# A change to a kernel

A Trainium2 kernel in raw Bass. Each change is traced through the code before it is run; then its result is given, and at the end why.

## The inputs

From the reference program:

~~~python
kernel_name = 'mk_decoder_preln_d1_seqx_r4_a8ff14'
~~~

The reference program's inputs, by name, type and shape:

~~~text
x: float32 [8, 512, 256]
ctx_1024: float32 [8, 512, 256]
L0_attn_Wqkv: float32 [256, 768]
L0_attn_bqkv: float32 [768]
L0_attn_Wln: float32 [256, 256]
L0_attn_bln: float32 [256]
L0_xattn_Wq: float32 [1024, 256]
L0_xattn_bq: float32 [1024]
L0_xattn_Wk: float32 [1024, 256]
L0_xattn_bk: float32 [1024]
L0_xattn_Wv: float32 [1024, 256]
L0_xattn_bv: float32 [1024]
L0_xattn_Wo: float32 [256, 1024]
L0_xattn_bo: float32 [256]
L0_ffn_router_w: float32 [256, 16]
L0_ffn_router_b: float32 [16]
L0_ffn_w1: float32 [16, 256, 512]
L0_ffn_b1: float32 [16, 512]
L0_ffn_w2: float32 [16, 512, 256]
L0_ffn_b2: float32 [16, 256]
~~~

## The kernel

This version passes the check below. Parts that the changes do not touch are left out, as marked.

~~~python
from contextlib import ExitStack
import numpy as np
import concourse.bass as bass
from concourse import mybir
F32 = mybir.dt.float32
F32R = mybir.dt.float32r
BF16 = mybir.dt.bfloat16
I32 = mybir.dt.int32
ACT = mybir.ActivationFunctionType
ALU = mybir.AluOpType
AX = mybir.AxisListType
P = 128
B, S, D = 8, 512, 256
N_TILES = S // P
KC = D // P
H, HD = 16, 64
INNER = H * HD
PAIRS = H // 2
E, TOPK, FF = 16, 4, 512
FC = FF // P
TOKENS = B * S
ALL_TILES = TOKENS // P
ROWS = 256
RT = ROWS // P
REGION = TOKENS + ROWS
MOE_TILES = (TOKENS * TOPK + E * (ROWS - 1)) // ROWS
SURE_BATCHES = B - 2
FULL_AT_LEAST = -(-(SURE_BATCHES * S * TOPK - E * (ROWS - 1)) // ROWS)
SURE_TILES = 24
assert SURE_TILES <= FULL_AT_LEAST
LATE_TILES = MOE_TILES - SURE_TILES
WE = KC * FF
ID, GATE = D, D + 1
PAY = D + 1 + E
PAD_STEP = PAY - D
GATE_AT = (0, 32, 64)
NY, NT = 3, 5
ADD_STEP = 16 * RT
ADDS_FROM = 16 * N_TILES * TOPK * ((B - 1) // NY)
LN_EPS, EPS_SUM, EPS_NORM = 1e-5, 1e-7, 1e-12
NEG = -1e30
class Signal:
    def __init__(self, nc, stack, name, events, step=1):
        self.sem = stack.enter_context(nc.semaphore(name))
        self.order = list(events)
        self.value = {event: (i + 1) * step for i, event in enumerate(self.order)}
        self.given, self.step = 0, step
    def go_on(self, events):
        self.value |= {event: (len(self.order) + i + 1) * self.step for i, event in enumerate(events)}
        self.order += events
        return self
    def of(self, event):
        assert self.order[self.given] == event, (self.sem, self.order[self.given], event)
        self.given += 1
        return self.sem
class Waits:
    def __init__(self, engine):
        self.engine, self.passed = engine, {}
    def wait_ge(self, signal, event, when=True):
        if when and self.passed.get(id(signal), 0) < signal.value[event]:
            self.engine.wait_ge(signal.sem, signal.value[event])
            self.passed[id(signal)] = signal.value[event]
class Phase:
    def __init__(self, nc, stack, sems, name):
        self.nc, self.stack, self.sems, self.name = nc, stack, sems, name
    def sb(self, name, shape, dtype=F32):
        return self.stack.enter_context(self.nc.sbuf_tensor(f"{self.name}_{name}", shape, dtype))
    def bank(self, name):
        return self.stack.enter_context(self.nc.psum_tensor(f"{self.name}_{name}", [P, 512], F32))
    def banks(self, name, n):
        return self.stack.enter_context(self.nc.psum_tensor(f"{self.name}_{name}", [P, n, 512], F32))
    def counts(self, name, events):
        return Signal(self.nc, self.sems, f"{self.name}_{name}", events)
    def landed(self, name, events):
        return Signal(self.nc, self.sems, f"{self.name}_{name}", events, 16)
class Ahead:
    def __init__(self, nc, stack, cT0, xT0):
        sb = lambda name, shape, dtype=F32: stack.enter_context(nc.sbuf_tensor(f"ahead_{name}", shape, dtype))
# ... lines 79 to 91 left out
class Kept:
    def __init__(self, nc, stack, ahead):
        sb = lambda name, shape, dtype=F32: stack.enter_context(nc.sbuf_tensor(f"kept_{name}", shape, dtype))
        self.xn3 = sb("xn3", [P, N_TILES, PAY])
        self.rows_i = [sb(f"rows{i}", [P, N_TILES, TOPK], I32) for i in range(2)]
        self.x_in = [sb(f"x{i}", [P, RT, PAY]) for i in range(2)]
        self.used, self.warm = sb("used", [P, E]), sb("warm", [P, 1])
        self.b1 = [sb(f"b1_{i}", [P, FC]) for i in range(2)]
        bits, wide = ahead.bits[:].rearrange("p a b -> p (a b)").bitcast(F32), RT * (PAY - D)
        self.b1T, self.scr = bits[:, 0:E * FC], bits[:, 2 * P:2 * P + 6 * E].rearrange("p (i e) -> p i e", e=E)
        self.tail = [bits[:, E * FC + i * wide:E * FC + (i + 1) * wide].rearrange("p (a c) -> p a c", a=RT) for i in range(NT)]
class Tables:
    def __init__(self, sb, scr):
        self.scr, self.scr_i, self.of_tile = scr, sb("scr_i", [P, E], I32), sb("of_tile", [P, 7])
    @staticmethod
    def of_part(part):
        return ["one", "up", "tiles_i", "tiles", *(("less",) if part else ()), "cum", "hit", "owner", "hit_tiles", "before",
                *(("some", "first", "behind", "here", "used", "owner_some") if part else ()), "row",
                *(("row_used",) if part else ()), ("meets", 1), ("meets", 2), *(("row_on",) if part else ()), "row_up", "row_at",
                *(("row_past", "row_some") if part else ("limit", "part_first", "part")),
                "owner_out", "row_out", ("landed", 1), ("landed", 2)]
    def count_tiles(self, dve, w, done, part, kept, count):
        one, tiles, cum = (self.scr[:, i, :] for i in range(3))
# ... lines 115 to 120 left out
        w.wait_ge(done, "tiles_i")
        dve.tensor_copy(tiles, self.scr_i[:]).then_inc(done.of("tiles"), 1)
        w.wait_ge(done, "tiles")
        if part == 1:
            dve.tensor_tensor(tiles, tiles, kept.used[:], op=sub).then_inc(done.of("less"), 1)
            w.wait_ge(done, "less")
        dve.tensor_tensor_scan(cum, one, tiles, 0.0, mult, add).then_inc(done.of("cum"), 1)
    def find_owners(self, dve, w, done, part, number, kept):
        one, tiles, cum, hit = (self.scr[:, i, :] for i in range(4))
        owner, before, row, some, meets_1, meets_2, used = (self.of_tile[:, i:i + 1] for i in range(7))
# ... lines 131 to 134 left out
        dve.tensor_reduce(owner, hit, AX.X, add).then_inc(done.of("owner"), 1)
        dve.tensor_tensor(tiles, hit, tiles, op=mult).then_inc(done.of("hit_tiles"), 1)
        w.wait_ge(done, "hit_tiles")
        dve.tensor_reduce(before, tiles, AX.X, add).then_inc(done.of("before"), 1)
        if part == 1:
            behind, here = (self.scr[:, i, :] for i in (4, 5))
# ... lines 141 to 150 left out
        owner, before, row, some, meets_1, meets_2, used = (self.of_tile[:, i:i + 1] for i in range(7))
# ... lines 152 to 177 left out
    def transpose(self, pe, w, done, bank, ident):
        w.wait_ge(done, done.order[-5])
        for i, column in enumerate((0, 2, 4, 5)):
            m = pe.transpose(bank[0:1, i * P:(i + 1) * P], self.of_tile[:, column:column + 1], ident[:])
        return m
    def give_out(self, dve, done, part, bank, ahead, routing):
        first, n = (0, SURE_TILES) if part == 0 else (SURE_TILES, LATE_TILES)
        dve.tensor_copy(routing["owner"][:, first:first + n], bank[0:1, 0:n]).then_inc(done.of("owner_out"), 1)
        dve.tensor_copy(routing["first_row"][:, first:first + n], bank[0:1, P:P + n]).then_inc(done.of("row_out"), 1)
        for back in (1, 2):
            skip = back if part == 0 else 0
            dve.tensor_tensor(routing["landed"][back - 1][:, first + skip:first + n], bank[0:1, (1 + back) * P + skip:(1 + back) * P + n],
                              ahead.landed_before[:, first + skip - back:first + n - back], op=ALU.add
                              ).then_inc(done.of(("landed", back)), 1)
def split3(a, b):
    (ah, al), (bh, bl) = a, b
    return ((al, bh), (ah, bl), (ah, bh))
def f32(ap):
    return ap.bitcast(F32)
def row_of(vector, n):
    return vector.rearrange("(a n) -> a n", a=1).broadcast_to([P, n])
def over_tiles(row, tiles):
    return row.rearrange("p (a c) -> p a c", a=1).broadcast_to([P, tiles, row.shape[1]])
def over_columns(ap, n):
    return ap.rearrange("p (t a) -> p t a", a=1).broadcast_to([P, ap.shape[1], n])
def first_attention(nc, sems, d, x1_dram, W, ahead, routing):
    with ExitStack() as stack:
        p = Phase(nc, stack, sems, "a1")
        sb, signal, landed = p.sb, p.counts, p.landed
# ... lines 207 to 234 left out
        T = [p.bank(f"T{i}") for i in range(2)]
        work = [p.bank(f"work{i}") for i in range(4)]
        KV, NB = p.bank("KV"), p.bank("NB")
# ... lines 238 to 240 left out
        tiles = [(b, t) for b in batches for t in range(N_TILES)]
# ... lines 242 to 322 left out
            def turn(key):
                i = turn_at[key]
                w.wait_ge(work_ev, turns[i - 4] if i >= 4 else None, i >= 4)
                return bank_of(key)
            def transpose_x(b):
                w.wait_ge(x_norm, b)
                for c in range(KC):
                    w.wait_ge(sqT_hi, (b - 2, c), b >= 2)
                    w.wait_ge(sqT_lo, (b - 2, c), b >= 2)
                    w.wait_ge(xT_lo, (b - 1, c), b == 1)
                    for t in range(N_TILES):
                        m = pe.transpose(T[c][:, t * P:(t + 1) * P], xn[:, t, c * P:(c + 1) * P], ident[:])
                    m.then_inc(xT_pe.of((b, c)), 1)
# ... lines 336 to 431 left out
        def scalar(act):
            w = Waits(act)
            def transpose_x(b):
                w.wait_ge(work_pe, ("vv", b - 1, N_TILES - 1) if b >= 1 else None, b >= 1)
                for c in range(KC):
                    w.wait_ge(xT_pe, (b, c))
                    act.activation(xT[0][:, c, :], T[c][:], ACT.Copy).then_inc(xT_hi.of((b, c)), 1)
            def square(b, u):
                w.wait_ge(sqT_pe, (b - 2, KC - 1), b >= 2)
# ... lines 441 to 451 left out
            def split_v(b, u):
                ts = slice(2 * u, 2 * u + 2)
                w.wait_ge(work_ev, ("vv", b, 2 * u + 1))
                w.wait_ge(kv_pe, b - 2, b >= 2)
                act.activation(v[b % 2][0][:, ts, :], vv[:, ts, 0:D], ACT.Copy).then_inc(v_hi.of((b, u)), 1)
            def split_k(b, u):
                ts = slice(2 * u, 2 * u + 2)
                w.wait_ge(k2_ev, (b, u))
                w.wait_ge(kv_pe, b - 1, b >= 1)
                act.activation(k2s[0][:, ts, :], k2[:, ts, :], ACT.Copy).then_inc(k2_hi.of((b, u)), 1)
            def fourth(b, u):
                ts = slice(2 * u, 2 * u + 2)
                w.wait_ge(k2_ev, (b, u))
                w.wait_ge(nb_pe, b - 1, b >= 1)
                act.activation(k4[:, ts, :], k2[:, ts, :], ACT.Square).then_inc(k4_ev.of((b, u)), 1)
# ... lines 467 to 474 left out
            for c in range(KC):
                for j in range(2):
                    js = slice(j * D, (j + 1) * D)
                    act.activation(Wall[0][:, c, js], stage[:, c, js], ACT.Identity, bias=w_mean[:, c, j:j + 1])
            act.activation(Wall[0][:, :, 512:768], stage[:, :, 512:768], ACT.Copy).then_inc(w_hi.of("qkv"), 1)
            w.wait_ge(wln_in, "in")
            act.activation(Wln[0][:], wln32, ACT.Copy).then_inc(w_hi.of("wln"), 1)
            w.wait_ge(wvT_in, "in")
            act.activation(WvT[0][:], wvT32, ACT.Copy).then_inc(w_hi.of("wvT"), 1)
            w.wait_ge(bvT_in, "in")
            act.activation(bvB[0], over_columns(bvT[:], P), ACT.Copy).then_inc(w_hi.of("bvB"), 1)
            transpose_x(0)
            for b in range(B + 1):
# ... lines 488 to 495 left out
                if done >= 0:
                    w.wait_ge(work_pe, ("y", done - 1, 1) if done >= 1 else None, done >= 1)
                    for c in range(KC):
                        w.wait_ge(sqT_pe, (done, c))
                        act.activation(sqT[0][:, c, :], T[c][:], ACT.Copy).then_inc(sqT_hi.of((done, c)), 1)
                    w.wait_ge(kv_pe, done)
                    act.activation(kvT[0][:], KV[:].rearrange("p (k n) -> p k n", k=KC), ACT.Copy
# ... lines 503 to 506 left out
                if k is not None:
                    name, c = chunks[k]
                    w.wait_ge(chunk_loaded, k)
                    w.wait_ge(chunk_scaled, k, name == "WqT")
                    act.activation(W[name][0][:, c, :], chunk_in, ACT.Copy).then_inc(chunk_hi.of(k), 1)
                if b == len(chunks) + 1:
                    w.wait_ge(ctx_in, 0)
                    act.activation(ahead.cT0[0][:], ahead.ctx32[:], ACT.Copy).then_inc(ctx_hi.of(0), 1)
                if b < B:
                    fourth(b, 0)
# ... lines 517 to 532 left out
            def find_mean(b):
                w.wait_ge(x_loaded[b % 3] if b < B else x1_back, b % B)
                w.wait_ge(x_norm, b - 1, b >= 1)
                for t in range(N_TILES):
                    i = dve.bn_stats(stats[:, t, :], x_of(b)[:, t, :])
                i.then_inc(x_stats.of(b), 1)
                w.wait_ge(x_stats, b)
                for t in range(N_TILES):
                    i = dve.bn_aggr(mv[:, t, :], stats[:, t, :])
                i.then_inc(x_mv.of(b), 1)
                w.wait_ge(x_mv, b)
                dve.tensor_scalar(rstd[:], mv[:, :, 1], LN_EPS, None, add).then_inc(x_var.of(b), 1)
            def normalise(b):
                w.wait_ge(x_rstd, b)
                w.wait_ge(xT_pe, (b - 1, KC - 1), b >= 1)
                for t in range(N_TILES):
                    i = dve.tensor_scalar(xn[:, t, :], x_of(b)[:, t, :], mv[:, t, 0:1], rstd[:, t:t + 1], sub, mult)
                i.then_inc(x_norm.of(b), 1)
            def transpose_x(b):
                w.wait_ge(work_pe, ("vv", b - 1, N_TILES - 1) if b >= 1 else None, b >= 1)
                for c in range(KC):
                    w.wait_ge(xT_hi, (b, c))
                    dve.tensor_tensor(xT[1][:, c, :], T[c][:], f32(xT[0][:, c, :]), op=sub).then_inc(xT_lo.of((b, c)), 1)
            def take_qk(b, t):
                w.wait_ge(b_mean_of, "centered")
                w.wait_ge(squared, (b - 1, t, "q4") if b >= 1 else None, b >= 1)
                w.wait_ge(work_pe, ("qk", b, t))
                dve.tensor_tensor(qk[:, t, :], bank_of(("qk", b, t))[:], bias[:, 0:512], op=add
                                  ).then_inc(work_ev.of(("qk", b, t)), 1)
            def take_vv(b, t):
                w.wait_ge(vl_bias, "sum")
                w.wait_ge(v_hi, (b - 1, t // 2), b >= 1)
                w.wait_ge(v_lo, (b - 1, t // 2), b >= 1)
                w.wait_ge(xb_ev, (b - 1, t // 2), b >= 1)
                w.wait_ge(work_pe, ("vv", b, t))
                dve.tensor_tensor(vv[:, t, :], bank_of(("vv", b, t))[:], bias[:, 512:1024], op=add
                                  ).then_inc(work_ev.of(("vv", b, t)), 1)
# ... lines 570 to 583 left out
            def split_k(b, u):
                ts = slice(2 * u, 2 * u + 2)
                w.wait_ge(kv_pe, b - 1, b >= 1)
                w.wait_ge(k2_hi, (b, u))
                dve.tensor_tensor(k2s[1][:, ts, :], k2[:, ts, :], f32(k2s[0][:, ts, :]), op=sub).then_inc(k2_lo.of((b, u)), 1)
            def weigh_q(b):
                r, aq = s4[b % 2], s2[b % 2][:, :, 0]
                w.wait_ge(s4_root, b)
                w.wait_ge(s2_inv, (b, 1))
                dve.tensor_tensor(r[:], r[:], aq, op=mult).then_inc(s4_a.of(b), 1)
                w.wait_ge(s4_a, b)
                dve.tensor_scalar(r[:], r[:], EPS_NORM, float(S) ** 0.5, ALU.max, mult).then_inc(s4_b.of(b), 1)
                w.wait_ge(s4_b, b)
                dve.reciprocal(r[:], r[:]).then_inc(s4_c.of(b), 1)
                w.wait_ge(s4_c, b)
                w.wait_ge(work_ev, ("y", b - 1, 1) if b >= 1 else None, b >= 1)
                dve.tensor_tensor(qf[:], r[:], aq, op=mult).then_inc(qf_ev.of(b), 1)
            def take_y(b, u):
                w.wait_ge(xb_ev, (b, u))
                w.wait_ge(qf_ev, b)
                w.wait_ge(x1_stored[b % 2], b - 2, b >= 2)
                w.wait_ge(work_pe, ("y", b, u))
                for t in (2 * u, 2 * u + 1):
                    i = dve.scalar_tensor_tensor(x1[b % 2][:, t, :], bank_of(("y", b, u))[:, (t % 2) * D:(t % 2 + 1) * D],
                                                 qf[:, t:t + 1], x_in[b % 3][:, t, :], op0=mult, op1=add)
                i.then_inc(work_ev.of(("y", b, u)), 1)
            def get_b2_ready():
                w.wait_ge(b2_in, len(GATE_AT) - 1)
                dve.tensor_copy(b2_hi[:], b2[:]).then_inc(b2_ready.of("cast"), 1)
                w.wait_ge(b2_ready, "cast")
                hi_rows, lo_rows = slice(0, GATE_AT[2]), slice(GATE_AT[2], P)
                dve.tensor_copy(ahead.b2s[hi_rows, :], b2[hi_rows]).then_inc(b2_ready.of("hi"), 1)
                dve.tensor_tensor(ahead.b2s[lo_rows, :], b2[lo_rows], f32(b2_hi[lo_rows]), op=sub).then_inc(b2_ready.of("lo"), 1)
            def repeat_halves():
                w.wait_ge(mask_set, "maskb")
                for odd in range(2):
                    for half_ in range(2):
                        mine, theirs = slice(HD * odd, HD * odd + HD), slice(HD * half_, HD * half_ + HD)
                        dve.tensor_copy(ahead.ident_of[mine, half_, :], identb[theirs])
                        i = dve.tensor_copy(ahead.mask_of[mine, half_, :], maskb[theirs])
                i.then_inc(halves_set.of(0), 1)
                w.wait_ge(small_in, "rb")
                dve.tensor_scalar(ahead.bqT[:], ahead.bqT[:], HD ** -0.5, None, mult).then_inc(bq_scaled.of(0), 1)
# ... lines 627 to 730 left out
            def find_mean(b):
                w.wait_ge(x_var, b)
                pool.tensor_tensor(rstd[:], rstd[:], power[:], op=ALU.pow).then_inc(x_rstd.of(b), 1)
            def add_x(b, u):
                ts = slice(2 * u, 2 * u + 2)
                w.wait_ge(v_hi, (b, u))
                w.wait_ge(kv_pe, b - 2, b >= 2)
                pool.tensor_tensor(v[b % 2][1][:, ts, :], vv[:, ts, 0:D], f32(v[b % 2][0][:, ts, :]), op=ALU.subtract
                                   ).then_inc(v_lo.of((b, u)), 1)
                w.wait_ge(x_loaded[b % 3], b)
                w.wait_ge(x_norm, b)
                pool.tensor_tensor(x_in[b % 3][:, ts, :], vv[:, ts, D:512], x_in[b % 3][:, ts, :], op=ALU.add
                                   ).then_inc(xb_ev.of((b, u)), 1)
# ... lines 744 to 807 left out
BLOCKS = (3, 2, 1)
ROWS_OF = {3: (3,), 2: (2,), 1: (1, 0)}
PROB_AT = {3: 0, 2: 512, 1: 896, 0: 1152}
SCORE_COL = {3: 0, 2: 0, 1: 0, 0: 256}
MIN_COLS = 256
PROB_T_AT = {0: 0, 1: 512, 3: 896, 2: 1024}
TRIANGLE = 1280
TURNS = (((0, (0,)),), ((0, (1, 3)),), ((1, (0,)),), ((1, (1, 3)),), ((0, (2,)), (1, (2,))))
V_LATE = {2: 0, 3: 1, 4: 2, 5: 3}
V_EARLY = {0: 2, 1: 3}
V_NEXT = {5: 0, 7: 1}
LOAD_W2 = ((2, 4), (4, 8), (14, 16), (0, 2), (12, 14), (8, 10), (10, 12))
OF_LOAD = {e_: i for i, (first, last) in enumerate(LOAD_W2) for e_ in range(first, last)}
TURN_AT, LOW_BY_POOL = 14, (10, 13, 11)
CHAIN = {1: [("find3", B - 1)], 2: [("norm3", B - 1)], 3: [("transpose_x3", (B - 1, c)) for c in range(KC)], 4: [("route", B - 1)],
         5: [("choose", B - 1)], 6: [("mark", B - 1), ("weigh_gates", B - 1)], 7: [("place", B - 1)], 8: [("turn_gates", B - 1)],
         9: [("add_b2", (B - 1, 0))], 10: [("add_b2", (B - 1, 1))]}
ALONE = [at for steps in CHAIN.values() for at in steps if at[0] in ("transpose_x3", "route", "place", "turn_gates", "add_b2")]
ROUTE = ("logits", "top", "shift")
CHOOSE = ("sum", "inv", "prob", "top8")
MARK = ("guard", "marked", "mask", "mask16")
WEIGH = ("kept", "kept_sum", "kept_inv", "weight", "gate_hi", "gate_again", "gate_lo")
PLACE = ("pos", "count", "key", "key_masked", "key8")
ROUTING = {"route": ROUTE, "choose": CHOOSE, "mark": MARK, "weigh_gates": WEIGH, "place": PLACE}
SCATTERS, ALL_ROWS = 8, N_TILES * TOPK
SCATTER_AT = {7: ((0, 3), (1, 2), (2, 1)), 0: ((3, 3), (4, 2), (5, 1)), 1: ((6, 3), (7, 2))}
# ... lines 834 to 896 left out
def cross_attention(nc, sems, spent, d, x1_dram, x1_stored, out, rows_dram, routing, W, projecting, ahead, kept, hold, plan):
    with ExitStack() as stack:
        p = Phase(nc, stack, sems, "xa")
        sb, signal, landed = p.sb, p.counts, p.landed
        upper = lambda name, shape: projecting.enter_context(nc.sbuf_tensor(f"xa_{name}", shape, F32R, side="right"))
# ... lines 902 to 932 left out
        own = lambda name, shape, dtype=F32: heads.enter_context(nc.sbuf_tensor(f"xa_{name}", shape, dtype))
# ... lines 934 to 946 left out
        SB = [p.banks(f"S{i}", 2) for i in range(2)]
# ... lines 948 to 989 left out
        scattered = [landed(f"scattered{i}", [(b, t, k) for b in batches[:-1] if of_batch(b) == i for t in range(N_TILES) for k in range(TOPK)])
                     for i in range(NY + 1)]
        last_scatter = (N_TILES - 1, TOPK - 1)
        bank_of, turn = {}, 0
# ... lines 994 to 1005 left out
        def bank(step, at):
            if (step, at) in alone_after:
                return SB[0][:, 1, :]
            return work[bank_of[step, at] % len(work)]
# ... lines 1010 to 1034 left out
        def tensor(pe, w, step, at):
            def work_bank(step, at):
                if (step, at) in alone_after:
                    w.wait_ge(*alone_after[step, at])
                    return bank(step, at)
                n = bank_of[step, at]
                if n >= len(work):
                    w.wait_ge(*freed_by[n - len(work)])
                return work[n % len(work)]
            if step == "transpose_x":
                b, c = at
                w.wait_ge(ln[2]["norm"], b)
                PJ = work_bank(step, at)
# ... lines 1048 to 1050 left out
            elif step in ("project_k", "project_q"):
# ... lines 1052 to 1061 left out
                PJ = work_bank(step, at)
# ... lines 1063 to 1067 left out
            elif step == "project_v":
# ... lines 1069 to 1072 left out
                PJ = work_bank(step, at)
# ... lines 1074 to 1102 left out
            elif step == "turn":
                n, turn = at
                w.wait_ge(s_norm, (n, 1))
                PJ = work_bank(step, at)
# ... lines 1107 to 1114 left out
            elif step == "weigh":
# ... lines 1116 to 1119 left out
                OB = work_bank(step, at)
# ... lines 1121 to 1128 left out
            elif step == "output":
# ... lines 1130 to 1135 left out
                PJ = work_bank(step, at)
# ... lines 1137 to 1142 left out
            elif step == "transpose_x3":
                b, c = at
                w.wait_ge(ln[3]["norm"], b)
                PJ = work_bank(step, at)
# ... lines 1147 to 1149 left out
            elif step == "route":
                b = at
                w.wait_ge(x3_ev, (b, KC - 1))
                PJ = work_bank(step, at)
# ... lines 1154 to 1158 left out
            elif step == "place":
                b = at
                w.wait_ge(r_dve, (b, "mask16"))
                PJ = work_bank(step, at)
# ... lines 1163 to 1169 left out
            elif step == "turn_gates":
                b = at
                w.wait_ge(r_dve, (b, "gate_lo"))
                PJ = work_bank(step, at)
# ... lines 1174 to 1176 left out
            elif step == "add_b2":
                b, u = at
                w.wait_ge(gates_ev, b)
                PJ = work_bank(step, at)
# ... lines 1181 to 1184 left out
            elif step == "tables_turn":
                PJ = work_bank(step, at)
                tables.transpose(pe, w, t_dve, PJ, ident).then_inc(tables_pe.of(0), 1)
        def scalar(act, w, step, at):
            if step == "begin":
                act.dma_start(Wo32, d['WoT'].rearrange("(k p) n -> p k n", p=P)).then_inc(Wo_in.of(0), 16)
            elif step == "split_ctx":
                b = at
                w.wait_ge(ctx_in, b)
                w.wait_ge(k_pe, (b - 2) * PAIRS + PAIRS - 1, b >= 2)
                act.activation(cT[b % 2][0][:], ctx32[:], ACT.Copy).then_inc(c_hi.of(b), 1)
            elif step == "transpose_x":
                b, c = at
                w.wait_ge(x_pe, at)
                w.wait_ge(q_pe, (b - 1) * PAIRS + PAIRS - 1)
                act.activation(xT[0][:, c, :], bank(step, at)[:], ACT.Copy).then_inc(x_hi.of(at), 1)
            elif step in ("project_k", "project_q"):
                n = at
# ... lines 1203 to 1209 left out
            elif step == "project_v":
                n, t = at
                w.wait_ge(v_pe, at)
                w.wait_ge(pv_pe, (4 * (n - 2) + 3, 1), n >= 2)
                act.activation(v[n % 2][:, t, :], bank(step, at)[:], ACT.Copy).then_inc(v_ev.of(at), 1)
            elif step == "soften":
                n, blk = at
# ... lines 1217 to 1227 left out
            elif step == "turn":
# ... lines 1229 to 1233 left out
                if both:
                    act.activation(probT[:, :, first_col:TRIANGLE], bank(step, at)[:].rearrange("p (a c) -> p a c", a=2), ACT.Copy
                                   ).then_inc(t_ev.of(at), 1)
                else:
                    act.activation(probT[:, odd, first_col:first_col + 512], bank(step, at)[:], ACT.Copy
                                   ).then_inc(t_ev.of(at), 1)
            elif step == "keep":
# ... lines 1241 to 1248 left out
            elif step == "split_wo":
                w.wait_ge(Wo_in, 0)
                act.activation(Wo[0][:], Wo32, ACT.Copy).then_inc(Wo_hi.of(0), 1)
            elif step == "transpose_x3":
                b, c = at
                w.wait_ge(x3_pe, at)
                w.wait_ge(lg_pe, b - 1, b >= 1)
                w.wait_ge(x_pe, (min(b + 1, B - 1), KC - 1))
                act.activation(xn3T[:, c, :], bank(step, at)[:], ACT.Copy).then_inc(x3_ev.of(at), 1)
            elif step == "choose":
                b = at
# ... lines 1260 to 1263 left out
            elif step == "high_w2":
# ... lines 1265 to 1272 left out
                w.wait_ge(w2_in[OF_LOAD[at]], OF_LOAD[at])
                act.activation(W2_hi[:, mine], f32(W2_lo[:, mine]), ACT.Copy).then_inc(w2_hi.of(at), 1)
            elif step == "turn_gates":
                b = at
                w.wait_ge(gates_pe, b)
                w.wait_ge(b2_pe, (b - 1, 1), b >= 1)
                act.activation(gatesT[:], bank(step, at)[:], ACT.Copy).then_inc(gates_ev.of(b), 1)
            elif step == "warm":
                act.activation(kept.warm[:], number[:], ACT.Gelu)
        def vector(dve, w, step, at):
            def stats_of(n, b, x):
                stats, mv, rstd = norms[n]
                w.wait_ge(ln[n]["norm"], b - 1, b - 1 in ln[n]["norm"].value)
                for t in range(N_TILES):
                    i = dve.bn_stats(stats[:, t, :], x[:, t, :])
                i.then_inc(ln[n]["stats"].of(b), 1)
                w.wait_ge(ln[n]["stats"], b)
                for t in range(N_TILES):
                    i = dve.bn_aggr(mv[:, t, :], stats[:, t, :])
                i.then_inc(ln[n]["mv"].of(b), 1)
                w.wait_ge(ln[n]["mv"], b)
                dve.tensor_scalar(rstd[:], mv[:, :, 1], LN_EPS, None, ALU.add).then_inc(ln[n]["var"].of(b), 1)
            def apply_norm(n, b, x, out):
                _, mv, rstd = norms[n]
                w.wait_ge(ln[n]["rstd"], b)
                for t in range(N_TILES):
                    i = dve.tensor_scalar(out[:, t, 0:D], x[:, t, :], mv[:, t, 0:1], rstd[:, t:t + 1], ALU.subtract,
                                          ALU.mult)
                i.then_inc(ln[n]["norm"].of(b), 1)
# ... lines 1302 to 1412 left out
            elif step == "weigh_gates":
                b = at
                pr, gate = probs[:, :, 0:E], xn3[:, :, GATE:GATE + E]
                w.wait_ge(ln[3]["norm"], b)
                w.wait_ge(r_dve, (b, "mask"))
# ... lines 1418 to 1444 left out
            elif step == "place":
                b = at
                PJ = bank(step, at)
# ... lines 1448 to 1476 left out
        def gpsimd(pool, w, step, at):
# ... lines 1478 to 1505 left out
            elif step == "scatter":
                b, part, n, blk = at
                w.wait_ge(s_norm, (n, blk))
                for i in range(part * ALL_ROWS // SCATTERS, (part + 1) * ALL_ROWS // SCATTERS):
                    t, k = divmod(i, TOPK)
                    pool.indirect_dma_start(
                        rows_dram, bass.IndirectOffsetOnAxis(rows_i[b % 2][:, t, k:k + 1], 0), xn3[:, t, :], None
                    ).then_inc(scattered[of_batch(b)].of((b, t, k)), 16)
        engines = {"tensor": tensor, "scalar": scalar, "vector": vector, "gpsimd": gpsimd, "sync": sync}
# ... lines 1515 to 1517 left out
FEW, MORE, MORE_AT = 2, 4, 20
CHAIN_AT, CHAIN_END = 3, 12
LATE_ROOM = 536
def experts(nc, sems, d, rows_dram, out, routing, held, ahead, kept, gone):
    with ExitStack() as stack:
        p = Phase(nc, stack, sems, "ex")
        sb, signal, landed = p.sb, p.counts, p.landed
        W2_hi, W2_lo = held["w2_hi"], held["w2_lo"]
        ident, rows_i, xn3, pads = ahead.ident, kept.rows_i[(B - 1) % 2], kept.xn3, ahead.spare
        b1T, tail, sent = kept.b1T, kept.tail, gone["scattered"]
        as_w1 = lambda tile: tile[:].rearrange("p a b -> p (a b)").rearrange("p (k n) -> p k n", k=KC)
        two = lambda name, shape: tuple(sb(f"{name}{part}", shape, F32R) for part in range(2))
        xT_of, w1_of, h_of = (lambda i, name=name, shape=shape: two(f"{name}{i}", shape) for name, shape in
                              (("xT", [P, KC, ROWS]), ("w1_", [P, KC, FF]), ("hT", [P, FC, ROWS])))
        y_of = lambda i: sb(f"y{i}", [P, RT, D])
        xT1, w1_1 = xT_of(1), w1_of(1)
        h32, hT, y = sb("h32", [P, FC, ROWS]), [h_of(0), h_of(1)], [y_of(0), y_of(1)]
# ... lines 1535 to 1537 left out
        w1_raw = [*(as_w1(tile) for tile in (ahead.ctx32, ahead.x1_0)), *(sb(f"w1_raw{i}", [P, KC, FF])[:] for i in (2, 3))]
        x_in = [*kept.x_in, *(xn3[:].rearrange("p (i a) c -> p i a c", a=RT)[:, i] for i in range(2))]
        w1, xT = [w1_of(0), w1_1], [xT_of(0), xT1]
        y.append(y_of(2))
        XB = [p.bank(f"X{i}") for i in range(2)]
        HB = [p.bank(f"H{i}") for i in range(4)]
        YB = [p.bank(f"Y{i}") for i in range(2)]
        owner_i, row_i = routing["owner"], routing["first_row"]
        flat = lambda t: t.rearrange("p a b -> p (a b)")
        tiles = list(range(MOE_TILES))
        buffer_of = {j: j % (FEW if j < MORE_AT else MORE) for j in tiles}
        in_buffer_before = {j: max((i for i in tiles[:j] if buffer_of[i] == buffer_of[j]), default=None) for j in tiles}
        halves = [(j, u) for j in tiles for u in range(FC // 2)]
        pad_set, pad_at = signal("pad_set", ["zero", "id"]), signal("pad_at", [0])
        padded = landed("padded", [(e_, a) for e_ in range(E) for a in range(RT)])
        t_dve, tables_pe = signal("t_dve", Tables.of_part(1)), signal("tables_pe", [0])
        scattered = landed("scattered", [(t, k) for t in range(N_TILES) for k in range(TOPK)])
        x_loaded = [landed(f"x_loaded{i}", [j for j in tiles if buffer_of[j] == i]) for i in range(MORE)]
        added = [sent[i].go_on([(j, a) for j in tiles[i::NY] for a in range(RT)]) for i in range(NY)]
        clear = signal("clear", tiles[1:])
        t_pe, x_hi, x_lo, tail_set = (signal(n, tiles) for n in ("t_pe", "x_hi", "x_lo", "tail_set"))
        w1_hi, w1_lo, b1_ev = (signal(n, tiles) for n in ("w1_hi", "w1_lo", "b1_ev"))
        w1_loaded = [landed(f"w1_loaded{i}", [j for j in tiles if buffer_of[j] == i]) for i in range(MORE)]
        h_pe, gelu, h_hi, h_lo = (signal(n, halves) for n in ("h_pe", "gelu", "h_hi", "h_lo"))
        y_pe, y_ev = signal("y_pe", tiles), signal("y_ev", tiles)
        bank_of = {j: 0 if CHAIN_AT <= j < CHAIN_END else j % 2 for j in tiles}
        x_bank = lambda j: XB[bank_of[j]]
        in_bank_before = {j: max((i for i in tiles[:j] if bank_of[i] == bank_of[j]), default=None) for j in tiles}
        end, last = B * PAIRS - 1, (N_TILES - 1, TOPK - 1)
        def sync(sp, w, step, j):
            if step == "load_x":
                w.wait_ge(gone["t_dve"], ("landed", 2))
                w.wait_ge(sent[gone["of_batch"](SURE_BATCHES - 1)], (SURE_BATCHES - 1, *last))
                w.wait_ge(sent[gone["of_batch"](B - 2)], (B - 2, *last), j >= SURE_TILES)
                w.wait_ge(scattered, last, j >= SURE_TILES or buffer_of[j] >= FEW)
                w.wait_ge(t_dve, ("landed", 2), j >= SURE_TILES)
                w.wait_ge(padded, (E - 1, RT - 1), j >= SURE_TILES)
                before = in_buffer_before[j]
                w.wait_ge(t_pe, before, before is not None)
                w.wait_ge(tail_set, before, before is not None)
                row = sp.value_load(row_i[0:1, j:j + 1], min_val=0, max_val=E * REGION - ROWS)
                sp.dma_start(x_in[buffer_of[j]][:], rows_dram[bass.ds(row, ROWS), :].rearrange("(p a) c -> p a c", p=P)
                             ).then_inc(x_loaded[buffer_of[j]].of(j), 16)
            elif step == "pad":
                w.wait_ge(pad_at, 0)
                w.wait_ge(pad_set, "id")
                row = sp.value_load(pad_i[0:1, j:j + 1], min_val=0, max_val=E * REGION - ROWS)
                for a in range(RT):
                    sp.dma_start(rows_dram[bass.ds(row, ROWS), :].rearrange("(p a) c -> p a c", p=P)[:, a, :],
                                 pads[:, a * PAD_STEP:a * PAD_STEP + PAY]).then_inc(padded.of((j, a)), 16)
            elif step == "load_w1":
# ... lines 1589 to 1595 left out
                w.wait_ge(gone["x2_out"], B - 1, j >= MORE_AT)
                own = sp.value_load(owner_i[0:1, j:j + 1], min_val=0, max_val=E - 1)
                sp.dma_start(w1_raw[buffer_of[j]], d['w1'][bass.ds(own, 1)].rearrange("a (k p) n -> p (a k) n", p=P)
                             ).then_inc(w1_loaded[buffer_of[j]].of(j), 16)
        def tensor(pe, w, step, j):
# ... lines 1601 to 1604 left out
            elif step == "turn_x":
# ... lines 1606 to 1612 left out
                for c in range(KC):
                    for a in range(RT):
                        m = pe.transpose(x_bank(j)[:, c * ROWS + a * P:c * ROWS + (a + 1) * P],
                                         x_in[buffer_of[j]][:, a, c * P:(c + 1) * P], ident[:])
# ... lines 1617 to 1621 left out
                w.wait_ge(x_lo, j)
                w.wait_ge(gone["x2_ev"], (B - 1, 1, 1), j == 1)
                w.wait_ge(gone["b2_ev"], (B - 2, 1), j == 1)
                w.wait_ge(gone["o_lo"], end, j == 1)
                w.wait_ge(gone["t_ev"], (end, len(TURNS) - 1), j == 1)
                for u in range(FC // 2):
                    bank = HB[2 * (j % 2) + u]
                    w.wait_ge(gelu, (j - 2, u), j >= 2)
                    for f in (2 * u, 2 * u + 1):
                        terms = [(ww, xx, c) for c in range(KC) for ww, xx in split3(w1[j % 2], xT[j % 2])]
                        for i, (ww, xx, c) in enumerate(terms):
                            m = pe.matmul(bank[:, (f % 2) * ROWS:(f % 2 + 1) * ROWS], ww[:, c, f * P:(f + 1) * P],
                                          xx[:, c, :], start=(i == 0), stop=(i == len(terms) - 1))
                    m.then_inc(h_pe.of((j, u)), 1)
            elif step == "results":
                bank = YB[j % 2]
                w.wait_ge(y_ev, j - 2, j >= 2)
                w.wait_ge(gone["low_w2"], 12)
                w.wait_ge(gone["low_w2_pool"], 11)
                w.wait_ge(t_dve, ("landed", 2), j >= SURE_TILES)
                own = pe.value_load(owner_i[0:1, j:j + 1], min_val=0, max_val=E - 1)
                for a in range(RT):
                    terms = [(hh, W2, f) for f in range(FC) for hh, W2 in split3(hT[j % 2], (W2_hi, W2_lo))]
                    for i, (hh, W2, f) in enumerate(terms):
                        w.wait_ge(h_hi, (j, f // 2))
                        w.wait_ge(h_lo, (j, f // 2))
                        m = pe.matmul(bank[:, a * D:(a + 1) * D], hh[:, f, a * P:(a + 1) * P],
                                      W2[:, bass.ds(own * WE + f * D, D)],
                                      start=(i == 0), stop=(i == len(terms) - 1))
                m.then_inc(y_pe.of(j), 1)
        def scalar(act, w, step, j):
            if step == "turn_x":
                w.wait_ge(t_pe, j)
                w.wait_ge(gone["pv_pe"], (end, 1))
                w.wait_ge(gone["out_pe"], (B - 1, 1, 1), j == 1)
                w.wait_ge(h_pe, (j - 2, FC // 2 - 1), j >= 2)
                act.activation(xT[j % 2][0][:], x_bank(j)[:].rearrange("p (c s) -> p c s", c=KC), ACT.Copy
                               ).then_inc(x_hi.of(j), 1)
            elif step == "hidden":
                w.wait_ge(b1_ev, j)
                for u in range(FC // 2):
                    fs = slice(2 * u, 2 * u + 2)
                    w.wait_ge(h_pe, (j, u))
                    w.wait_ge(h_lo, (j - 1, u), j >= 1)
                    for f in (2 * u, 2 * u + 1):
                        i = act.activation(h32[:, f, :], HB[2 * (j % 2) + u][:, (f % 2) * ROWS:(f % 2 + 1) * ROWS],
                                           ACT.Gelu, bias=b1[j % 2][:, f:f + 1])
                    i.then_inc(gelu.of((j, u)), 1)
                    w.wait_ge(gelu, (j, u))
                    w.wait_ge(y_pe, j - 2, j >= 2)
                    act.activation(hT[j % 2][0][:, fs, :], h32[:, fs, :], ACT.Copy).then_inc(h_hi.of((j, u)), 1)
            elif step == "results":
                w.wait_ge(y_pe, j)
                w.wait_ge(added[j % NY], (j - NY, RT - 1), j >= NY)
                w.wait_ge(tail_set, j)
                w.wait_ge(t_dve, ("landed", 2), j >= SURE_TILES)
                own = act.value_load(owner_i[0:1, j:j + 1], min_val=0, max_val=E - 1)
                for a in range(RT):
                    i = act.activation(y[j % NY][:, a, :], YB[j % 2][:, a * D:(a + 1) * D], ACT.Copy,
                                       scale=tail[j % NT][:, a, bass.ds(own + GATE - D, 1)])
                i.then_inc(y_ev.of(j), 1)
        def vector(dve, w, step, j):
            if step == "count_tiles":
                dve.tensor_tensor(pad_i[:], routing["count"][0:1, :], ahead.region[:], op=ALU.add).then_inc(pad_at.of(0), 1)
                tables.count_tiles(dve, w, t_dve, 1, kept, routing["count"])
            elif step == "find_owners":
                tables.find_owners(dve, w, t_dve, 1, ahead.number, kept)
            elif step == "find_rows":
                tables.find_rows(dve, w, t_dve, 1, ahead.number, kept, routing["count"])
            elif step == "give_tables":
                w.wait_ge(tables_pe, 0)
                tables.give_out(dve, t_dve, 1, XB[0], ahead, routing)
            elif step == "split_w1":
                w.wait_ge(w1_loaded[buffer_of[j]], j)
                w.wait_ge(gone["b1_in"], 0)
                w.wait_ge(gone["pv_pe"], (end, 1))
                w.wait_ge(gone["out_pe"], (B - 1, 1, 1), j == 1)
                w.wait_ge(h_pe, (j - 2, FC // 2 - 1), j >= 2)
                dve.tensor_copy(flat(w1[j % 2][0][:]), flat(w1_raw[buffer_of[j]])).then_inc(w1_hi.of(j), 1)
                w.wait_ge(w1_hi, j)
                dve.tensor_tensor(flat(w1[j % 2][1][:]), flat(w1_raw[buffer_of[j]]), f32(flat(w1[j % 2][0][:])),
                                  op=ALU.subtract).then_inc(w1_lo.of(j), 1)
                w.wait_ge(gelu, (j - 2, FC // 2 - 1), j >= 2)
                w.wait_ge(t_dve, ("landed", 2), j >= SURE_TILES)
                own = dve.value_load(owner_i[0:1, j:j + 1], min_val=0, max_val=E - 1)
                dve.tensor_copy(b1[j % 2][:], b1T[:, bass.ds(own * FC, FC)]).then_inc(b1_ev.of(j), 1)
            elif step == "turn_x":
                w.wait_ge(x_loaded[buffer_of[j]], j)
                w.wait_ge(added[(j - NT) % NY], (j - NT, RT - 1), j >= NT)
                dve.tensor_copy(tail[j % NT], x_in[buffer_of[j]][:, :, D:PAY]).then_inc(tail_set.of(j), 1)
                w.wait_ge(x_hi, j)
                dve.tensor_tensor(xT[j % 2][1][:], x_bank(j)[:].rearrange("p (c s) -> p c s", c=KC),
                                  f32(xT[j % 2][0][:]), op=ALU.subtract).then_inc(x_lo.of(j), 1)
            elif step == "hidden":
                for u in range(FC // 2):
                    fs = slice(2 * u, 2 * u + 2)
                    w.wait_ge(h_hi, (j, u))
                    dve.tensor_tensor(hT[j % 2][1][:, fs, :], h32[:, fs, :], f32(hT[j % 2][0][:, fs, :]),
                                      op=ALU.subtract).then_inc(h_lo.of((j, u)), 1)
        def gpsimd(pool, w, step, j):
            if step == "scatter_last":
                t, k = divmod(j, TOPK)
                pool.indirect_dma_start(rows_dram, bass.IndirectOffsetOnAxis(rows_i[:, t, k:k + 1], 0), xn3[:, t, :], None
                                        ).then_inc(scattered.of((t, k)), 16)
            elif step == "pad_rows":
                pool.memset(pads[:], 0.0).then_inc(pad_set.of("zero"), 1)
                w.wait_ge(pad_set, "zero")
                for a in range(RT):
                    i = pool.iota(pads[:, ID + a * PAD_STEP:ID + a * PAD_STEP + 1].bitcast(I32), [[1, 1]], base=TOKENS + a,
                                  channel_multiplier=RT)
                i.then_inc(pad_set.of("id"), 1)
            elif step == "results":
                w.wait_ge(tail_set, j)
                w.wait_ge(t_dve, ("landed", 2), j >= SURE_TILES)
                w.wait_ge(gone["x2_out"], B - 1, j >= SURE_TILES)
                earlier = [j - back for back in (1, 2) if j >= back]
                values = [pool.value_load(routing["landed"][j - before - 1][0:1, j:j + 1], min_val=ADD_STEP,
                                          max_val=added[before % NY].value[before, RT - 1]) for before in earlier]
                for before, value in zip(earlier, values):
                    pool.wait_ge(added[before % NY].sem, value)
                if earlier:
                    pool.sem_inc(clear.of(j), 1)
                    w.wait_ge(clear, j)
                w.wait_ge(y_ev, j)
                for a in range(RT):
                    pool.indirect_dma_start(out, bass.IndirectOffsetOnAxis(tail[j % NT][:, a, 0:1].bitcast(I32), 0),
                                            y[j % NY][:, a, :], None, compute_op=ALU.add
                                            ).then_inc(added[j % NY].of((j, a)), 16)
            elif step == "finish":
                for i in tiles[-NY:]:
                    w.wait_ge(added[i % NY], (i, RT - 1))
        return {"tensor": tensor, "scalar": scalar, "vector": vector, "gpsimd": gpsimd, "sync": sync}
def routing_tiles(nc, stack):
    sb = lambda n, shape, dt=F32: stack.enter_context(nc.sbuf_tensor("routing_" + n, shape, dt))
    return {"count": sb("count", [P, E]), "owner": sb("owner", [1, MOE_TILES], I32),
            "landed": [sb(f"landed{i}", [1, MOE_TILES], I32) for i in range(2)],
            "first_row": sb("first_row", [1, MOE_TILES], I32)}
def decoder_layer(nc, d, out):
    with ExitStack() as stack:
        scratch = lambda n, shape: nc.dram_tensor(n, shape, F32, kind="Internal").ap()
        x1_dram = scratch("x1_rows", [B, P, N_TILES, D])
        rows_dram = scratch("expert_rows", [E * REGION, PAY])
        projecting = ExitStack()
        W = {name: tuple(projecting.enter_context(nc.sbuf_tensor(f"{name}_{part}", [P, KC, INNER], F32R, side="right"))
                         for part in ("hi", "lo")) for name in ("WkT", "WqT", "WvT")}
        cT0, xT0 = (tuple(projecting.enter_context(nc.sbuf_tensor(f"ahead_{name}_{part}", [P, KC, S], F32R, side="right"))
# ... lines 1768 to 1771 left out
        first = early.enter_context(nc.semaphore("first"))
        x1_stored = first_attention(nc, early, d, x1_dram, W, ahead, routing)
        spent = range(first.num, early.enter_context(nc.semaphore("spent")).num + 1)
        held = {}
        def hold(name):
            held[name] = stack.enter_context(nc.sbuf_tensor("experts_" + name, [P, E * WE], F32R, side="right"))
            return held[name]
# ... lines 1779 to 1784 left out
        def tensor(pe):
            w = Waits(pe)
            for step, at in plan:
                attend["tensor"](pe, w, step, at)
                apply_experts["tensor"](pe, w, step, at)
        def scalar(act):
            w = Waits(act)
            for step, at in plan:
                attend["scalar"](act, w, step, at)
                apply_experts["scalar"](act, w, step, at)
        def vector(dve):
            w = Waits(dve)
            for step, at in plan:
                attend["vector"](dve, w, step, at)
                apply_experts["vector"](dve, w, step, at)
        def gpsimd(pool):
            w = Waits(pool)
            for step, at in plan:
                attend["gpsimd"](pool, w, step, at)
                apply_experts["gpsimd"](pool, w, step, at)
        def sync(sp):
            w = Waits(sp)
            for step, at in plan:
                attend["sync"](sp, w, step, at)
                apply_experts["sync"](sp, w, step, at)
# ... lines 1810 to 1815 left out
def kernel(**inputs):
    import concourse.bacc as bacc
    from concourse.bass_utils import run_bass_kernel_spmd
    take = lambda name: np.asarray(inputs[name])
    own = {n: take(f"L0_attn_{n}") for n in ("Wqkv", "bqkv", "Wln", "bln")}
    own |= {n: take(f"L0_xattn_{n}") for n in ("bq", "bk", "bv", "bo")}
    own |= {n + "T": take(f"L0_xattn_{n}").T for n in ("Wq", "Wk", "Wv", "Wo")}
    own |= {n: take(f"L0_ffn_{n}") for n in ("router_w", "router_b", "w1", "w2", "b2")}
    own["WvT1"] = own["Wqkv"][:, 2 * D:].T
    own["b1T"] = take("L0_ffn_b1").reshape(E, FC, P).transpose(2, 0, 1).reshape(P, E * FC)
    own["x"] = take("x")
    own["ctxT"] = take("ctx_1024").transpose(0, 2, 1)
    nc = bacc.Bacc("TRN2", target_bir_lowering=False, num_devices=1, dynamic_dma_scratch_size=8192)
    arrays, d = {}, {}
    for name, a in own.items():
        arrays["in_" + name] = np.ascontiguousarray(a)
        d[name] = nc.dram_tensor("in_" + name, a.shape, F32, kind="ExternalInput").ap()
    out = nc.dram_tensor("out", (TOKENS + ROWS, D), F32, kind="ExternalOutput").ap()
# ... lines 1834 to 1837 left out
~~~

## The check

Each version is built for the chip and then run in the instruction-level simulator with its race detector on. The run must end, and the outputs must be finite and agree with the reference within bounds. A version can fail by a data race, a semaphore race, a deadlock, NaN or inf, wrong values, a read of memory that it has not written, or a refusal by the build. The simulator fills memory that was never written with NaN and refuses most reads of bytes that still belong to an earlier tile.

## Change 1, to the kernel above

~~~diff
--- before.py
+++ after.py
@@ -1559,7 +1559,7 @@
         w1_hi, w1_lo, b1_ev = (signal(n, tiles) for n in ("w1_hi", "w1_lo", "b1_ev"))
         w1_loaded = [landed(f"w1_loaded{i}", [j for j in tiles if buffer_of[j] == i]) for i in range(MORE)]
         h_pe, gelu, h_hi, h_lo = (signal(n, halves) for n in ("h_pe", "gelu", "h_hi", "h_lo"))
-        y_pe, y_ev = signal("y_pe", tiles), signal("y_ev", tiles)
+        y_pe, y_ev = (signal(n, [(j, a) for j in tiles for a in range(RT)]) for n in ("y_pe", "y_ev"))
         bank_of = {j: 0 if CHAIN_AT <= j < CHAIN_END else j % 2 for j in tiles}
         x_bank = lambda j: XB[bank_of[j]]
         in_bank_before = {j: max((i for i in tiles[:j] if bank_of[i] == bank_of[j]), default=None) for j in tiles}
@@ -1634,21 +1634,20 @@
                                           xx[:, c, :], start=(i == 0), stop=(i == len(terms) - 1))
                     m.then_inc(h_pe.of((j, u)), 1)
             elif step == "results":
-                bank = YB[j % 2]
-                w.wait_ge(y_ev, j - 2, j >= 2)
                 w.wait_ge(gone["low_w2"], 12)
                 w.wait_ge(gone["low_w2_pool"], 11)
                 w.wait_ge(t_dve, ("landed", 2), j >= SURE_TILES)
                 own = pe.value_load(owner_i[0:1, j:j + 1], min_val=0, max_val=E - 1)
                 for a in range(RT):
                     terms = [(hh, W2, f) for f in range(FC) for hh, W2 in split3(hT[j % 2], (W2_hi, W2_lo))]
+                    w.wait_ge(y_ev, (j - 1, a), j >= 1)
                     for i, (hh, W2, f) in enumerate(terms):
                         w.wait_ge(h_hi, (j, f // 2))
                         w.wait_ge(h_lo, (j, f // 2))
-                        m = pe.matmul(bank[:, a * D:(a + 1) * D], hh[:, f, a * P:(a + 1) * P],
+                        m = pe.matmul(YB[a][:, 0:D], hh[:, f, a * P:(a + 1) * P],
                                       W2[:, bass.ds(own * WE + f * D, D)],
                                       start=(i == 0), stop=(i == len(terms) - 1))
-                m.then_inc(y_pe.of(j), 1)
+                    m.then_inc(y_pe.of((j, a)), 1)
         def scalar(act, w, step, j):
             if step == "turn_x":
                 w.wait_ge(t_pe, j)
@@ -1668,18 +1667,17 @@
                                            ACT.Gelu, bias=b1[j % 2][:, f:f + 1])
                     i.then_inc(gelu.of((j, u)), 1)
                     w.wait_ge(gelu, (j, u))
-                    w.wait_ge(y_pe, j - 2, j >= 2)
+                    w.wait_ge(y_pe, (j - 2, RT - 1), j >= 2)
                     act.activation(hT[j % 2][0][:, fs, :], h32[:, fs, :], ACT.Copy).then_inc(h_hi.of((j, u)), 1)
             elif step == "results":
-                w.wait_ge(y_pe, j)
                 w.wait_ge(added[j % NY], (j - NY, RT - 1), j >= NY)
                 w.wait_ge(tail_set, j)
                 w.wait_ge(t_dve, ("landed", 2), j >= SURE_TILES)
                 own = act.value_load(owner_i[0:1, j:j + 1], min_val=0, max_val=E - 1)
                 for a in range(RT):
-                    i = act.activation(y[j % NY][:, a, :], YB[j % 2][:, a * D:(a + 1) * D], ACT.Copy,
-                                       scale=tail[j % NT][:, a, bass.ds(own + GATE - D, 1)])
-                i.then_inc(y_ev.of(j), 1)
+                    w.wait_ge(y_pe, (j, a))
+                    act.activation(y[j % NY][:, a, :], YB[a][:, 0:D], ACT.Copy,
+                                       scale=tail[j % NT][:, a, bass.ds(own + GATE - D, 1)]).then_inc(y_ev.of((j, a)), 1)
         def vector(dve, w, step, j):
             if step == "count_tiles":
                 dve.tensor_tensor(pad_i[:], routing["count"][0:1, :], ahead.region[:], op=ALU.add).then_inc(pad_at.of(0), 1)
@@ -1742,8 +1740,8 @@
                 if earlier:
                     pool.sem_inc(clear.of(j), 1)
                     w.wait_ge(clear, j)
-                w.wait_ge(y_ev, j)
                 for a in range(RT):
+                    w.wait_ge(y_ev, (j, a))
                     pool.indirect_dma_start(out, bass.IndirectOffsetOnAxis(tail[j % NT][:, a, 0:1].bitcast(I32), 0),
                                             y[j % NY][:, a, :], None, compute_op=ALU.add
                                             ).then_inc(added[j % NY].of((j, a)), 16)
~~~

### Trace

1. The hunks in order.
   - Signals: `y_pe` and `y_ev` change from one event per tile to one per `(j, a)`.
   - PE `results`: the bank `YB[j % 2]` with columns `a*D` becomes `YB[a][:, 0:D]`. The wait `y_ev, j - 2` becomes `y_ev, (j - 1, a)` inside the loop, and the increment moves into the loop.
   - ACT `hidden`: the wait on `y_pe` becomes `(j - 2, RT - 1)`.
   - ACT `results`: the wait on `y_pe` moves into the loop as `(j, a)`. The source becomes `YB[a][:, 0:D]`, and every activation increments `y_ev`.
   - Pool `results`: the wait on `y_ev` moves into the loop as `(j, a)`, ahead of each accumulating scatter.

2. Event counts. `MOE_TILES = (16384 + 4080) // 256 = 79`, and RT = 2, so each signal has 158 events. `(j, a)` has value 2j + a + 1: (0,0) is 1, (0,1) is 2, (40,0) is 81 and (78,1) is 158. The list is built j-major and a-minor, and PE and ACT each call `of` in that order, so `assert self.order[self.given] == event` holds. `h_pe` over `halves` already has 79 * 2 = 158 values with the same step. Each signal is raised by one engine only.

3. Key types. Does a printed wait still use the old integer key? The printed uses of `y_pe` are ACT `hidden` and ACT `results`; those of `y_ev` are PE and Pool. All four are converted. Parts of `tensor`, `sync` and `scalar` are left out, and no judgement rests on them.

4. Shapes. `YB[a][:, 0:D]` is 256 fp32, or 1 KiB, inside one 2 KiB bank. `YB` has two banks and a runs over 0 and 1. The matmul output and the ACT source are both [128, 256], matching `y[j % NY][:, a, :]`. PE writes PSUM and ACT reads it, which is legal for both. No buffer is added.

5. PSUM reuse in the steady state, tile 40.
   - PE (40,0) waits `y_ev` (39,0) = 79, so ACT has finished reading `YB[0]`. It then runs 12 matmuls into `YB[0]` and raises `y_pe` to 81.
   - PE (40,1) waits `y_ev` (39,1) = 80 before writing `YB[1]`.
   - ACT waits 81, reads `YB[0]` and raises `y_ev` to 81. It then waits 82 for `YB[1]`.
   - Tile 41 on `YB[0]` waits 81. The last tile, 78, waits 157 - 1 = 156 for a = 0? Correction: (77,0) is 2*77 + 1 = 155, and (77,1) is 156.
   
   Every overwrite follows the read of the same bank.

6. Bank collision. Could PE write a bank while ACT reads it? While ACT reads `YB[0]` for (j,0), PE may be writing `YB[1]` for (j,1), a different bank. The Trainium skill's PSUM page says different banks run clean. PE comes back to `YB[0]` only after `y_ev` (j,0). Both orders close.

7. Accumulation bits. Each a-group starts with `start=(i == 0)` and ends before the other begins. Each is now alone in its bank, so no clear reaches an open sum.

8. First trip. Tile 0 skips the `y_ev` wait, as `j >= 1` is false, and `(−1, a)` is not looked up because `when` is tested first. Tile 0 now writes `YB[1]`, which earlier was first written by tile 1. Does cross attention still hold that bank?
   - Allocation in `experts` is X0, X1, H0..H3, Y0, Y1. If banks are handed out in order, Y0 is bank 6 and Y1 is bank 7. Cross attention has `SB` with four banks and `work`, whose members are left out.
   - The printed guards on the PE queue are in `hidden` at j == 1: `x2_ev (B-1,1,1)`, `b2_ev (B-2,1)`, `o_lo end` and `t_ev (end, last)`. They cover the kinds of step that use `work`.
   - These waits come before `results` 0 only if the plan places hidden(1) ahead of results(0). `attention_plan` is left out.

9. What do the printed lines imply about that order? In the passing version `results` 0 writes `YB[0]` with no printed bank guard except `low_w2` 12 and `low_w2_pool` 11. Hence `YB[0]`, if it came from `work`, was protected either by hidden(1) running earlier or by those waits. The double `hT[j % 2]`, with `hidden` waiting `y_pe` of j - 2, fits a plan in which hidden(j+1) precedes results(j). In that plan `YB[1]` at tile 0 lies behind the same four waits. The one-bank-per-tile scheme could also have had `YB[1]` guarded only later, so this stays the main residue. No printed line shows a collision.

10. The last chain steps for B - 1 run beside the expert tiles. Which bank do they write? `if (step, at) in alone_after: return SB[0][:, 1, :]`, which belongs to `SB`, and `bank_of` keeps the X bank at 0 for tiles 3 to 11 on that account. That is not a Y bank, so those steps do not meet the new use.

11. Deadlock. The engines walk one `plan`. PE results(j) waits on ACT results(j-1), an earlier step. Within step j, PE (j,0) needs nothing from ACT step j; ACT (j,0) needs PE (j,0), and Pool (j,0) needs ACT (j,0). PE (j,1) waits only on (j-1,1). ACT results(j-1) waits `added` of (j-1-NY), also earlier. No cycle forms, even though the slack fell from two tiles to one.

12. `hT` reuse. ACT writes `hT[j % 2][0]` after `y_pe` (j-2,1), the final matmul of that tile. Matmuls complete in program order by the TensorE page of the Trainium skill, so the a = 0 reads are finished too. DVE writes the low half after `h_hi`, which carries that order.

13. `y` and `tail`. ACT waits `added (j - NY, RT - 1)`, for j = 3 the full count of both scatters of tile 0, before either half of `y[0]` is rewritten. ACT `results` keeps `tail_set` ahead of both scale reads. `tail` is rewritten after `added` of j - 5; those adds follow `y_ev` (j-5,0) and (j-5,1), so both ACT reads are done.

14. Pool. Scatter a = 0 now starts after `y_ev` (j,0), when `y[..][:, 0, :]` is complete. Scatter a = 1 waits `y_ev` (j,1) and reads only that half. The dynamic `added` waits and `clear` stay ahead of both scatters, so the order between adds of different tiles is unchanged. The removed wait `y_ev, j` guarded these two reads, and each has its own replacement.

15. Values. The terms, their order, the bias-free copy and the gate scale are unchanged, so the numbers are the same.

16. Forecast. The steady state, counts, data reuse and deadlock all close. The riskiest new access is tile 0's write of `YB[1]`; it is closed by the j == 1 waits in `hidden` if that step precedes results(0), which the structure supports. The leftover risk is a race at that bank. A pass is the more likely outcome.

Verdict before the run: it passes the check (chance of passing: 77 in 100).

### Result

The version passed the check.

## Why change 1 passed

A near version failed with a data race:

~~~text
PsumBankConflict: PSUM bank conflict (core 0): Activation READ(ex_Y0) and the earlier PE WRITE(ex_Y0) both use PSUM bank 6, partitions 0-31, and nothing orders them: the earlier instruction is PE instruction #7764 and engine Activation is only synchronized with PE instructions through #7752.
Prior Instruction I-10753 :  PE Matmult out=[dt.float32@ex_Y0_set+256:[[512, 128], [1, 256]]] in=[dt.float32r@experts_w2_hi_set:R[PE_tmp_10735][[16384, 128], [1, 256]], dt.float32r@ex_hT00_set+896:[[1024, 128], [1, 128]]] start_tensor_calc=False stop_tensor_calc=True tile_size=(128, 128) tile_position=(0, 0)  update:S[ex_y_pe]++1
[cut]
~~~

From that version to this one:

~~~diff
--- before.py
+++ after.py
@@ -1635,6 +1635,4 @@
                     m.then_inc(h_pe.of((j, u)), 1)
             elif step == "results":
-                bank = YB[j % 2]
-                w.wait_ge(y_ev, (j - 2, RT - 1), j >= 2)
                 w.wait_ge(gone["low_w2"], 12)
                 w.wait_ge(gone["low_w2_pool"], 11)
@@ -1643,8 +1641,9 @@
                 for a in range(RT):
                     terms = [(hh, W2, f) for f in range(FC) for hh, W2 in split3(hT[j % 2], (W2_hi, W2_lo))]
+                    w.wait_ge(y_ev, (j - 1, a), j >= 1)
                     for i, (hh, W2, f) in enumerate(terms):
                         w.wait_ge(h_hi, (j, f // 2))
                         w.wait_ge(h_lo, (j, f // 2))
-                        m = pe.matmul(bank[:, a * D:(a + 1) * D], hh[:, f, a * P:(a + 1) * P],
+                        m = pe.matmul(YB[a][:, 0:D], hh[:, f, a * P:(a + 1) * P],
                                       W2[:, bass.ds(own * WE + f * D, D)],
                                       start=(i == 0), stop=(i == len(terms) - 1))
@@ -1678,5 +1677,5 @@
                 for a in range(RT):
                     w.wait_ge(y_pe, (j, a))
-                    act.activation(y[j % NY][:, a, :], YB[j % 2][:, a * D:(a + 1) * D], ACT.Copy,
+                    act.activation(y[j % NY][:, a, :], YB[a][:, 0:D], ACT.Copy,
                                        scale=tail[j % NT][:, a, bass.ds(own + GATE - D, 1)]).then_inc(y_ev.of((j, a)), 1)
         def vector(dve, w, step, j):
~~~

The danger is the half-tile handshake itself. ACT now waits `y_pe, (j, a)`, so it reads half 0 while PE is still producing half 1. That holds only if the halves lie in different banks. The lines `m = pe.matmul(YB[a][:, 0:D]` and ACT's read of `YB[a][:, 0:D]` put them there, and `w.wait_ge(y_ev, (j - 1, a), j >= 1)` keeps PE off each bank until the previous tile's read of it is done.

The near version had the same per-half signals but kept both halves in `YB[j % 2]`. Its message shows a PE write to `ex_Y0` at +256, columns of half 1, against an ACT read of `ex_Y0`, bank 6. ACT was synchronized through #7752 and the write is #7764: 12 instructions later, the 4 * 3 matmuls of one half. ACT had therefore waited only for half 0. Disjoint columns do not help: the rule, from the message and the Trainium skill's PSUM page, is that two engines must not access one bank and quadrant at the same time.

In the kernel before the change, `w.wait_ge(y_pe, j)` followed both halves, so a shared bank was safe. Chip behaviour: not run.

The trace in hindsight. Steps 5 and 6 decided it: separate banks per half, and each overwrite after the read of `y_ev` (j-1, a). Step 9 is false where it says `results` 0 has "no printed bank guard except `low_w2` 12 and `low_w2_pool` 11": `w.wait_ge(h_hi, (j, f // 2))` and the `h_lo` wait also stand before its first matmul, and tie it to ACT's and DVE's earlier work. Step 8 says that the four waits "cover the kinds of step that use `work`"; they name signals of only some of those kinds, since `project_k`, `project_v`, `route` and `place` also call `work_bank`, and the trace did not check that the rest are ordered before them. Steps 8 and 9 rested on the left-out plan and `work` list, and guessed that hidden(1) precedes results(0). The pass settles that tile 0's first write of `YB[1]` raised no conflict in the simulator, not which wait protects it. The message confirms `ex_Y0` in bank 6.

To carry over. When a producer's completion signal is split from per tile to per half and another engine reads one half in PSUM before the other is done, check that the halves lie in different PSUM banks or quadrants, not just different columns, and that each bank's overwrite waits for the last read of that same bank.
